# A change to a kernel

A Trainium2 kernel in raw Bass. Each change is traced through the code before it is run; then its result is given, and at the end why.

## The inputs

From the reference program:

~~~python
kernel_name = 'mk_conv_seq_d2_conv_nchw96_r4_490bd8'
~~~

The reference program's inputs, by name, type and shape:

~~~text
x: float32 [4, 24, 64, 64]
L0_conv_rpb_table: float32 [225, 3]
L0_conv_qkv_w: float32 [72, 24]
L0_conv_qkv_b: float32 [72]
L0_conv_proj_w: float32 [24, 24]
L0_conv_proj_b: float32 [24]
L0_conv_norm1_g: float32 [24]
L0_conv_norm1_b: float32 [24]
L0_conv_norm2_g: float32 [24]
L0_conv_norm2_b: float32 [24]
L0_conv_pin_w: float32 [126, 24]
L0_conv_dw_w: float32 [126, 1, 3, 3]
L0_conv_pout_w: float32 [24, 63]
L1_conv_w1: float32 [24, 24]
L1_conv_b1: float32 [24]
L1_conv_g1: float32 [24]
L1_conv_be1: float32 [24]
L1_conv_m1: float32 [24]
L1_conv_v1: float32 [24]
L1_conv_wg: float32 [48, 48]
L1_conv_bg: float32 [48]
L1_conv_gg: float32 [48]
L1_conv_beg: float32 [48]
L1_conv_mg: float32 [48]
L1_conv_vg: float32 [48]
L1_conv_w2: float32 [24, 48]
L1_conv_b2: float32 [24]
L1_conv_g2: float32 [24]
L1_conv_be2: float32 [24]
L1_conv_m2: float32 [24]
L1_conv_v2: float32 [24]
L1_conv_wf1: float32 [96, 24]
L1_conv_bf1: float32 [96]
L1_conv_wf2: float32 [24, 96]
L1_conv_bf2: float32 [24]
~~~

## The kernel

This version passes the check below. Parts that the changes do not touch are left out, as marked.

~~~python
from contextlib import ExitStack
import concourse.bass as bass
from concourse import mybir
F32 = mybir.dt.float32
F32R = mybir.dt.float32r
ALU = mybir.AluOpType
ACT = mybir.ActivationFunctionType
AX = mybir.AxisListType
B, C, H, W = 4, 24, 64, 64
NT = H * W
WS, SHIFT = 8, 4
NH, HD = 3, 8
HID = 63
BC = B * C
G2 = 2 * C
F4 = 4 * C
CH = 512
NCH = NT // CH
WT = WS * WS
NREG = 4
KX = BC + 1 + NREG
TOK = CH // 128
GR = TOK * B
TA, TB = 5, 4
# ... lines 25 to 34 stand in the diff
PACK_AT, _at = {}, 0
for _name, (_r, _c) in PACK.items():
# ... lines 37 to 43 stand in the diff
    scratch = nc.dram_tensor("scratch", [B, C * NT], F32, kind="Internal").ap()
    with ExitStack() as ctx:
        def sb(stack, name, shape, dt=F32):
            return stack.enter_context(nc.sbuf_tensor(name, shape, dt))
        def sem(name):
            return ctx.enter_context(nc.semaphore(name))
        psum = ctx.enter_context(nc.psum_tensor("psum", [128, 8 * 512], F32))
        def bank(n, cols=512):
            return psum[:, 512 * n:512 * n + cols]
# ... lines 53 to 60 stand in the diff
            r, c = PACK[name]
            a = PACK_AT[name]
            return pk[0:r, a + c0:a + (c if c1 is None else c1)]
        def vec(n):
            return wt("vecs", n, n + 1)
        att = ExitStack()
        xin = sb(att, "xin", [KX, NT])
        xtok = sb(att, "xtok", [128, NCH, GR * C])
        biasr = sb(att, "biasr", [128, 2, 2, NH * WT], F32R)
        posr = sb(att, "posr", [128, 128], F32R)
        cen = sb(att, "cen", [128, 2, GR, C])
        cen2 = sb(att, "cen2", [128, 2, GR, C])
        sqr = sb(att, "sqr", [128, 2, GR, C])
        sums = sb(att, "sums", [128, 2, GR])
        squares = sb(att, "squares", [128, 2, GR])
        var = sb(att, "var", [128, 2, GR])
        rstd = sb(att, "rstd", [128, 2, GR])
        power = sb(att, "power", [128, GR])
        xhat = sb(att, "xhat", [128, TOK, BC])
        gained = sb(att, "gained", [128, GR, C])
        ytok = sb(att, "ytok", [128, 2, GR, C])
        xs = sb(att, "xs", [KX, 2, CH])
        stq = sb(att, "stq", [128, 2, 2, WS, 128])
        kmv = sb(att, "kmv", [128, 2, WS, NH, WT])
        val = sb(att, "val", [128, 2, WS // 2, 2, 3, VW])
        diff = sb(att, "diff", [128, 2, 2, 2 * NH * WT])
        mx = sb(att, "mx", [128, 2, 2 * NH])
        pt = sb(att, "pt", [128, 2, 768])
        rz = sb(att, "rz", [128, 2, 12, 2])
        ot = sb(att, "ot", [128, 2, 2, 12, 16])
        mt = sb(att, "mt", [BC + 1, CH])
        x1s = sb(att, "x1s", [BC, 2, 8, W])
# ... lines 93 to 99 stand in the diff
        x2 = sb(last, "x2", [BC, NT])
        h = sb(last, "h", [BC, NT])
        hmin = sb(last, "hmin", [BC, 2, W])
        hpart = sb(last, "hpart", [BC, 2, 2, W])
        wmin = sb(last, "wmin", [BC, H, 2])
        near = sb(last, "near", [BC, 2, 8, W])
        xj = sb(last, "xj", [BC, 2, CH])
        gg = sb(last, "gg", [BC, 2, 2, CH])
        x3 = sb(last, "x3", [BC, 2, CH])
# ... lines 109 to 115 stand in the diff
        shift_made, shift_ready = sem("shift_made"), sem("shift_ready")
        sum_ready, cen_ready, sqr_ready, ssq_ready, var_ready, rstd_ready, xhat_ready, xs_turned, xs_ready = (
            sem(n) for n in ("sum_ready", "cen_ready", "sqr_ready", "ssq_ready", "var_ready", "rstd_ready",
                             "xhat_ready", "xs_turned", "xs_ready"))
        rows_ready = sem("rows_ready")
        x1_turned, sum2_ready, cen2_ready, sqr2_ready, ssq2_ready, var2_ready, rstd2_ready = (
# ... lines 122 to 127 stand in the diff
        scores_made, max_ready, diff_ready, turned, probs_ready, mixed = (
            sem(n) for n in ("scores_made", "max_ready", "diff_ready", "turned", "probs_ready", "mixed"))
        rz_ready, ot_ready, out_turned, mt_ready, projected, x1s_ready, x1_ready = (
            sem(n) for n in ("rz_ready", "ot_ready", "out_turned", "mt_ready", "projected", "x1s_ready", "x1_ready"))
        borders, stack_in, edged = sem("borders"), [sem(f"stack_in{j}") for j in range(2)], sem("edged")
        conv_made, gelu_ready, gated_ready = sem("conv_made"), sem("gelu_ready"), sem("gated_ready")
        pout_made, x2_ready, w1_made, h_ready = sem("pout_made"), sem("x2_ready"), sem("w1_made"), sem("h_ready")
        hpart_ready, hmin_ready = sem("hpart_ready"), sem("hmin_ready")
        near_ready, xj_ready, wg_made, gg_ready = (
            sem(n) for n in ("near_ready", "xj_ready", "wg_made", "gg_ready"))
        w2_made, x3_ready, wf1_made, gf_ready, wf2_made, yo_ready = (
            sem(n) for n in ("w2_made", "x3_ready", "wf1_made", "gf_ready", "wf2_made", "yo_ready"))
        stored = [sem(f"stored{par}") for par in range(2)]
        S1, T1, S2, T2, SG, TG, BF = 0, 1, 2, 3, 4, 5, 6
        R1, R2, RG = 9, 10, 11
        def col(n, rows=BC):
            return small[0:rows, n:n + 1]
        def wait(eng, s, count):
            if isinstance(count, int) and count <= 0:
                return
            eng.wait_ge(s, count)
        def chunk(buf, n):
            return buf[:, bass.ts(n, CH)]
# ... lines 151 to 194 stand in the diff
                sp.dma_start(out_rows[:, c * CH:(c + 1) * CH], yo[:, c % 2, :]).then_inc(stored[c % 2], 16)
            for par in range(2):
                sp.wait_ge(stored[par], 16 * NCH // 2)
        @block.gpsimd
        def _(pool):
            g = nc.gpsimd
            g.memset(stq[:], 0.0)
            g.memset(power[:], -0.5).then_inc(y_stored[0], 16 * B)
            g.memset(mt[:], 1.0).then_inc(y_stored[1], 16 * B)
            g.memset(val[:], 0.0).then_inc(zeroed, 1)
            pool.wait_ge(zeroed, 1)
            blocks = val[:, :, :, :, :, :].rearrange("k a t p n c -> k (a t p n) c")
            for x in range(2):
# ... lines 208 to 217 stand in the diff
            def second_norm(i, par):
                m = 2 * i + par
                pool.wait_ge(cen2_ready, m + 1)
                g.tensor_tensor(gained[:, :, :], cen2[:, par],
                                wt("gain2").unsqueeze(1).to_broadcast([128, GR, C]), ALU.mult)\
                    .then_inc(gained_ready, 1)
                root(1, m + 1, var2_ready, rstd2_ready)
                pool.wait_ge(norm2_ready, m + 1)
                pool.wait_ge(y_stored[par], 16 * B * (i + 1))
                g.tensor_tensor(ytok[:, par], cen2[:, par],
                                wt("shift2").unsqueeze(1).to_broadcast([128, GR, C]), ALU.add)\
# ... lines 229 to 242 stand in the diff
                    root(0, m + 3, var_ready, rstd_ready)
                if second:
                    second_norm(i - 1, par)
                if before:
                    keep_x1(m - 1, 1 - par)
# ... lines 248 to 252 left out
            step(3, 0, first=False)
            step(3, 1, first=False)
# ... lines 255 to 257 left out
            def sub_near(c, par):
                pool.wait_ge(near_ready, 2 * (c + 1))
                wait(pool, wg_made, c - 1)
                g.tensor_tensor(xj[:, par, :], chunk(h, c), near[:, par].rearrange("p r w -> p (r w)"),
                                ALU.subtract).then_inc(xj_ready, 1)
# ... lines 263 to 268 left out
        def _(pe):
            mm = nc.tensor.matmul
            def make_qk(m, par):
                pe.wait_ge(xs_ready, m + 1)
                wait(pe, rows_ready, m + 1)
                wait(pe, x1s_ready, m - 2)
                mm(bank(6), wt("wq"), xs[:, par, :], start=True, stop=True).then_inc(q_made, 1)
                mm(bank(7), wt("wk"), xs[:, par, :], start=True, stop=True).then_inc(k_made, 1)
# ... lines 277 to 284 left out
            def turn_xhat(m):
                pe.wait_ge(xhat_ready, m + 1)
                for k in range(TOK):
                    l = nc.tensor.transpose(bank(7)[0:BC, 128 * k:128 * k + 128], xhat[:, k, :], wt("eye"))
                l.then_inc(xs_turned, 1)
# ... lines 290 to 309 left out
            def turn(t, w0):
                pe.wait_ge(diff_ready, 2 * (t + 1))
                wait(pe, probs_ready, t)
                for p in range(2):
                    for k in range(3):
                        at = 384 * p + 128 * k
# ... lines 316 to 318 left out
            def mix(m, l, par):
                t = 4 * m + l
                if l == 0:
                    pe.wait_ge(val_ready, m + 1)
# ... lines 323 to 326 left out
                for p in range(2):
                    for k in range(3):
                        at, src = VW * (6 * (l % 2) + 3 * p + k), 384 * p + 128 * k
# ... lines 330 to 339 left out
            def project(m):
                pe.wait_ge(mt_ready, m + 1)
                src = mt[:, :].rearrange("k (t j q) -> k j t q", j=2, q=WT)
                dst = bank(6)[0:BC].rearrange("k (t e q) -> k e t q", e=2, q=WT)
                for e in range(2):
                    for j in range(2):
                        at = BC * (2 * e + j)
                        l = mm(dst[:, e], wt("wproj", at, at + BC), src[:, j], start=(j == 0), stop=(j == 1))
                l.then_inc(projected, 1)
            def attend(m, par, coming=True, after=True, before=True, second=True):
                for l in range(4):
                    t = 4 * m + l
                    if after or l < 3:
                        turn(t + 1, (2 * l + 2) % WS)
                    if after or l < 2:
# ... lines 355 to 359 left out
                    if l == 0 and after:
                        make_qk(m + 1, 1 - par)
                    if l == 1 and after:
                        make_v(m + 1, 1 - par)
                    if l == 2:
                        pe.wait_ge(val_ready, m + 2 if after else m + 1)
# ... lines 366 to 369 left out
                    if l == 3:
                        if before:
                            project(m - 1)
                        if coming:
                            if second:
# ... lines 375 to 394 stand in the diff
                attend(2 * i, 0)
                attend(2 * i + 1, 1)
            attend(6, 0, coming=False)
            attend(7, 1, coming=False, after=False)
            pe.wait_ge(cen2_ready, 6)
# ... lines 400 to 404 left out
            turn_x1(7, 1)
            pe.wait_ge(folded, 1)
            pe.wait_ge(cen2_ready, 8)
            for b in range(B):
                pe.wait_ge(edged, b + 1)
# ... lines 410 to 417 stand in the diff
                for u in range(4):
                    n = 4 * i + u
                    wait(pe, x2_ready, n - 3)
                    for p in range(2):
                        l = mm(bank(u)[0:BC], wt("pout", BC * p, BC * p + BC), chunk(gated[:, p, :], n),
                               start=(p == 0), stop=(p == 1))
                    l.then_inc(pout_made, 1)
                for u in range(4):
# ... lines 426 to 428 left out
                    mm(bank(4 + u)[0:BC], wt("w1"), chunk(x2, n), start=True, stop=True).then_inc(w1_made, 1)
            pe.wait_ge(h_ready, NCH)
            def grapher_in(c, par):
                pe.wait_ge(xj_ready, c + 1)
                wait(pe, gg_ready, 2 * c)
                for p in range(2):
                    cols = (BC * p, BC * p + BC)
                    mm(bank(p)[0:BC], wt("wgh", *cols), chunk(h, c), start=True, stop=False)
                    l = mm(bank(p)[0:BC], wt("wgx", *cols), xj[:, par, :], start=False, stop=True)
# ... lines 438 to 451 left out
            def mlp_out(c, par):
                pe.wait_ge(gf_ready, c + 1)
                wait(pe, yo_ready, c)
                for f in range(3):
                    l = mm(bank(6)[0:BC], wt("wf2", BC * f, BC * f + BC), gf[:, par, f, :],
                           start=(f == 0), stop=(f == 2))
                l.then_inc(wf2_made, 1)
            for f in range(3):
                l = mm(bank(7)[:, f:f + 1], wt("wf1", 128 * f, 128 * f + 128), col(T2), start=True, stop=True)
# ... lines 461 to 472 left out
                    mlp_in(c, par)
            grapher_out(7, 1)
            mlp_out(6, 0)
            mlp_in(7, 1)
            mlp_out(7, 1)
# ... lines 478 to 487 stand in the diff
                    wait(act, ssq_ready, m)
                a(sqr[:, k], (cen2 if k else cen)[:, par], ACT.Square).then_inc(done, 1)
            def take_xs(m, par):
                act.wait_ge(xs_turned, m + 1)
                wait(act, v1_made, m - 1)
                a(xs[0:BC, par, :], bank(7)[0:BC], ACT.Identity, bias=vec(V_N1B), scale=vec(V_N1G))\
                    .then_inc(xs_ready, 1)
            def take_qk(m, par):
                act.wait_ge(q_made, m + 1)
                wait(act, scores_made, WS * (m - 1))
                for b in range(B):
                    rows = slice(32 * b, 32 * b + 32)
                    l = a(stq[rows, par, b // 2, :, 64 * (b % 2):64 * (b % 2) + 64],
                          bank(6)[rows].rearrange("p (w t) -> p w t", t=WT), ACT.Copy,
                          scale=wt("scales", 3, 4)[rows])
                l.then_inc(stq_ready, 1)
                act.wait_ge(k_made, m + 1)
                for i in range(NH):
                    base = kmv[:, par, 0, i, :]
                    dst = bass.AP(base.tensor, base.offset, [
                        base.ap[0], [2 * NH * WT, WS // 2], [NH * WT + (NH - 1 - 2 * i) * WT, 2], [1, WT]])
                    l = a(dst, bank(7).rearrange("p (w e t) -> p w e t", e=2, t=WT), ACT.Copy,
                          scale=wt("scales", i, i + 1))
                l.then_inc(kmv_ready, 1)
            def take_v(m, par):
# ... lines 513 to 521 left out
                l.then_inc(val_ready, 1)
            def take_out(m):
                act.wait_ge(out_turned, m + 1)
                wait(act, projected, m)
                a(mt[0:BC, :], bank(6)[0:BC], ACT.Copy).then_inc(mt_ready, 1)
# ... lines 527 to 530 left out
            def attend(m, par, coming=True, after=True, before=True, second=True):
                for l in range(4):
                    if after or l < 3:
                        exps(4 * m + l + 1, (l + 1) % 2)
                    if l == 0 and after:
                        take_qk(m + 1, 1 - par)
                    if l == 1:
                        if coming:
                            square(0, m + 2, par, cen_ready, sqr_ready)
                        if after:
# ... lines 541 to 543 left out
                    if l == 3:
                        if second:
                            square(1, m - 2, par, cen2_ready, sqr2_ready)
                        if coming:
# ... lines 548 to 558 stand in the diff
            with act.Fori(1, 3) as i:
                attend(2 * i, 0)
                attend(2 * i + 1, 1)
            attend(6, 0, coming=False)
            attend(7, 1, coming=False, after=False)
# ... lines 564 to 573 stand in the diff
                    n = 4 * i + u
                    act.wait_ge(w1_made, n + 1)
                    a(chunk(h, n), bank(4 + u)[0:BC], ACT.Identity, bias=col(T1), scale=col(S1)).then_inc(h_ready, 1)
            def gelu_g(c, par):
                act.wait_ge(wg_made, c + 1)
                wait(act, w2_made, c - 1)
                for p in range(2):
                    a(gg[:, par, p, :], bank(p)[0:BC], ACT.Gelu, bias=col(TG), scale=col(SG)).then_inc(gg_ready, 1)
            def gelu_f(c, par):
                act.wait_ge(wf1_made, c + 1)
                wait(act, wf2_made, c - 1)
                for f in range(3):
                    l = a(gf[:, par, f, :], bank(3 + f), ACT.Gelu, bias=small[:, BF + f:BF + f + 1])
# ... lines 587 to 600 left out
        def _(dve):
            v = nc.vector
            def centre(k, m, par):
                if k == 0:
                    src = (xtok[:, m, :] if isinstance(m, int) else xtok[:, bass.ds(m, 1), :].rearrange(
                        "p a n -> p (a n)")).rearrange("p (g c) -> p g c", c=C)
                    wait(dve, xhat_ready, m - 1)
                    wait(dve, cen_ready, m)
                    summed, done, dst = sum_ready, cen_ready, cen[:, par]
                else:
                    src = bank(7)[:, 0:TOK * BC].rearrange("p (g c) -> p g c", c=C)
                    dve.wait_ge(x1_turned, m + 1)
                    if isinstance(m, int) and m >= 5:
                        dve.wait_ge(y_ready, m - 1)
                    summed, done, dst = sum2_ready, cen2_ready, cen2[:, par]
                v.tensor_reduce(sums[:, k, :], src, AX.X, ALU.add).then_inc(summed, 1)
                dve.wait_ge(summed, m + 1)
                v.scalar_tensor_tensor(dst, sums[:, k, :].unsqueeze(2).to_broadcast([128, GR, C]), -1.0 / C, src,
                                       ALU.mult, ALU.add).then_inc(done, 1)
            def variance(k, m):
                squared_, summed, done = ((sqr_ready, ssq_ready, var_ready), (sqr2_ready, ssq2_ready, var2_ready))[k]
                dve.wait_ge(squared_, m + 1)
                v.tensor_reduce(squares[:, k, :], sqr[:, k], AX.X, ALU.add).then_inc(summed, 1)
                dve.wait_ge(summed, m + 1)
                v.tensor_scalar(var[:, k, :], squares[:, k, :], 1.0 / C, LN_EPS, ALU.mult, ALU.add).then_inc(done, 1)
            def normalise(k, m, par):
                deviation = rstd[:, k, :].unsqueeze(2).to_broadcast([128, GR, C])
                if k == 0:
                    dve.wait_ge(rstd_ready, m + 1)
                    wait(dve, xs_turned, m)
                    v.tensor_tensor(xhat[:, :, :].rearrange("p k (b c) -> p (k b) c", c=C), cen[:, par],
                                    deviation, ALU.mult).then_inc(xhat_ready, 1)
                else:
# ... lines 634 to 677 stand in the diff
                for w in (w0, w0 + 1):
                    dve.wait_ge(scores_made, WS * m + w + 1)
                    v.tensor_reduce(mx[:, w % 2, :], by_head(w), AX.X, ALU.max).then_inc(max_ready, 1)
                wait(dve, turned, 4 * m + w0 // 2 - 1)
                for w in (w0, w0 + 1):
                    dve.wait_ge(max_ready, WS * m + w + 1)
                    dst = diff[:, (w0 // 2) % 2, :, NH * WT * (w % 2):NH * WT * (w % 2 + 1)]
                    v.tensor_tensor(dst.rearrange("p i (h k) -> p i h k", k=WT),
                                    by_head(w).rearrange("p (i h) k -> p i h k", i=2),
                                    mx[:, w % 2, :].rearrange("p (i h) -> p i h", i=2).unsqueeze(3)
                                    .to_broadcast([128, 2, NH, WT]), ALU.subtract).then_inc(diff_ready, 1)
            def divide(m, half, par):
                g = 2 * m + half
                dve.wait_ge(mixed, 2 * g + 2)
                o = bank(4 + half, 12 * VW).rearrange("p (n c) -> p n c", c=VW)
                v.reciprocal(rz[:, half], o[:, :, 4 * HD:4 * HD + 2]).then_inc(rz_ready, 1)
                dve.wait_ge(rz_ready, g + 1)
                wait(dve, out_turned, m - 1)
                for j in range(2):
                    rows = slice(64 * j, 64 * j + 64)
                    l = v.tensor_tensor(ot[rows, par, half].rearrange("p n (x d) -> p n x d", d=HD),
                                        o[rows, :, 2 * HD * j:2 * HD * j + 2 * HD]
                                        .rearrange("p n (x d) -> p n x d", d=HD),
                                        rz[rows, half].unsqueeze(3).to_broadcast([64, 12, 2, HD]), ALU.mult)
                l.then_inc(ot_ready, 1)
            def residual(m, par):
                dve.wait_ge(projected, m + 1)
                if isinstance(m, int) and m >= 5:
                    dve.wait_ge(x1_ready, m - 1)
                src = bank(6)[0:BC].rearrange("p (w r s) -> p w r s", r=WS, s=WS)
                add = chunk(xin[0:BC], m).rearrange("p (w r s) -> p w r s", r=WS, s=WS)
# ... lines 709 to 715 left out
            def copy_rows(m, par):
                wait(dve, v1_made, m - 1)
                v.tensor_copy(xs[BC:KX, par, :], chunk(xin[BC:KX], m)).then_inc(rows_ready, 1)
            def attend(m, par, coming=True, after=True, before=True, second=True):
                def ahead(l):
                    if after or l < 2:
                        subtract_max(m if l < 2 else m + 1, (2 * l + 4) % WS)
                ahead(0)
                if before:
                    divide(m - 1, 1, 1 - par)
                if coming:
                    centre(0, m + 2, par)
                ahead(1)
                if coming:
                    variance(0, m + 2)
                    copy_rows(m + 2, par)
                ahead(2)
                divide(m, 0, par)
                if coming:
                    normalise(0, m + 2, par)
                if second:
                    centre(1, m - 2, par)
                ahead(3)
                if second:
# ... lines 740 to 760 stand in the diff
            residual(7, 1)
            centre(1, 7, 1)
            variance(1, 7)
# ... lines 764 to 778 stand in the diff
                    u = NCH * b + c
# ... lines 780 to 787 stand in the diff
                part = hmin if n == 0 else hpart[:, n % 2]
                v.tensor_reduce(part[:, :, :], here.rearrange("p (r q w) -> p q w r", q=2, w=W), AX.X, ALU.min)\
                    .then_inc(hpart_ready, 1)
# ... lines 791 to 797 stand in the diff
                for u in range(4):
                    n = 4 * i + u
                    dve.wait_ge(pout_made, n + 1)
                    v.tensor_tensor(chunk(x2, n), bank(u)[0:BC],
                                    x1[:, 8 * n:8 * n + 8, :].rearrange("p r w -> p (r w)"), ALU.add)\
# ... lines 803 to 806 left out
            v.tensor_tensor(small[:, BF:BF + 3], bank(7)[:, 0:3], wt("bf1"), ALU.add).then_inc(shift_ready, 1)
            def nearest(c, par):
                wait(dve, xj_ready, c - 1)
                for q in range(2):
                    wm = wmin[:, bass.ts(c, 8), :].rearrange("p (r q) x -> p q r x", q=2)[:, q]
                    v.tensor_tensor(near[:, par].rearrange("p (r q) (w x) -> p q r w x", q=2, x=2)[:, q],
                                    hmin[:, q, :].rearrange("p (w x) -> p w x", x=2).unsqueeze(1)
                                    .to_broadcast([BC, 4, W // 2, 2]),
                                    wm.unsqueeze(2).to_broadcast([BC, 4, W // 2, 2]), ALU.min)\
                        .then_inc(near_ready, 1)
            def add_shortcut(c, par):
                dve.wait_ge(w2_made, c + 1)
                wait(dve, wf1_made, c - 1)
                v.scalar_tensor_tensor(x3[:, par, :], bank(2)[0:BC], col(S2), chunk(x2, c), ALU.mult, ALU.add)\
                    .then_inc(x3_ready, 1)
            def finish(i, par):
                dve.wait_ge(wf2_made, 2 * i + par + 1)
                wait(dve, stored[par], 16 * i)
                v.tensor_scalar(yo[:, par, :], bank(6)[0:BC], vec(V_BF2), None, ALU.add).then_inc(yo_ready, 1)
# ... lines 826 to 841 left out
def lay_out(a):
    import numpy as np
    f = np.float32
    img, half = np.arange(B), np.arange(2)
    def blocks(w, rows=None, cols=None):
        o, n = w.shape
        m = np.zeros((B * n, B * o), f)
# ... lines 849 to 859 stand in the diff
    for r in range(NREG):
        feat[1 + r] = region == r
    qkv_w, qkv_b = a["L0_conv_qkv_w"], a["L0_conv_qkv_b"]
    p = {n: np.zeros(shape, f) for n, shape in PACK.items()}
    for b in range(B):
        rows = slice(C * b, C * b + C)
        p["wq"][rows, 32 * b:32 * b + C] = qkv_w[0:C].T
        p["wk"][rows, 32 * b:32 * b + C] = qkv_w[C:2 * C].T
        p["wv"][rows, rows] = qkv_w[2 * C:].T
        p["wq"][BC, 32 * b:32 * b + C] = qkv_b[0:C]
        p["wk"][BC, 32 * b:32 * b + C] = qkv_b[C:2 * C]
        p["wv"][BC, rows] = qkv_b[2 * C:]
        for r in range(NREG):
            p["wq"][BC + 1 + r, 32 * b + C + r] = 1.0
            p["wk"][BC, 32 * b + C + r] = MASKED
            p["wk"][BC + 1 + r, 32 * b + C + r] = -MASKED
            p["scales"][32 * b + C + r, :] = 1.0
        for i in range(NH):
            p["scales"][32 * b + HD * i:32 * b + HD * i + HD, i] = 1.0
        p["scales"][32 * b:32 * b + C, 3] = HD ** -0.5
        pair, j = divmod(b, 2)
        for y, (odd, i) in enumerate(place for halves in PLACES for place in halves):
            at, to = 2 * C * pair + HD * y, BC * (2 * odd + j) + C * b
            p["wproj"][at:at + HD, to:to + C] = a["L0_conv_proj_w"][:, HD * i:HD * i + HD].T
        for odd in range(2):
# ... lines 885 to 892 left out
    at = (y[:, None] - y[None, :] + WS - 1) * (2 * WS - 1) + z[:, None] - z[None, :] + WS - 1
    p["rpb"][:] = a["L0_conv_rpb_table"][at].transpose(0, 2, 1).reshape(WT, NH * WT)
    p["posi"][:] = np.tile(np.eye(WT, dtype=f), (2, 2))
# ... lines 896 to 899 left out
    for n, name in enumerate(per_channel):
        p["vecs"][:, n] = np.tile(a[name], B)
    p["gain2"][:], p["shift2"][:] = a["L0_conv_norm2_g"], a["L0_conv_norm2_b"]
    p["vecs"][:, V_BNEPS] = BN_EPS
    for n, name in enumerate(["bg", "gg", "beg", "mg", "vg"]):
        p["vecs_g"][:, n] = np.tile(a["L1_conv_" + name], 2)
    p["bf1"][:] = np.tile(a["L1_conv_bf1"], B).reshape(3, 128).T
    pin, taps = a["L0_conv_pin_w"], a["L0_conv_dw_w"].reshape(2 * HID, 9)
    for part in range(2):
        outs, src = slice(64 * part, 64 * part + HID), slice(HID * part, HID * part + HID)
# ... lines 910 to 916 left out
    for n, (first, count) in enumerate(((0, TA), (TA, TB))):
# ... lines 918 to 920 left out
    pack = np.zeros((128, PACK_W), f)
    for n, (r, c) in PACK.items():
        pack[0:r, PACK_AT[n]:PACK_AT[n] + c] = p[n]
    tokens = x.reshape(BC, NT // 128, 128).transpose(2, 1, 0).reshape(128, -1)
# ... lines 925 to 935 left out
~~~

## The check

Each version is built for the chip and then run in the instruction-level simulator with its race detector on. The run must end, and the outputs must be finite and agree with the reference within bounds. A version can fail by a data race, a semaphore race, a deadlock, NaN or inf, wrong values, a read of memory that it has not written, or a refusal by the build. The simulator fills memory that was never written with NaN and refuses most reads of bytes that still belong to an earlier tile.

## Change 1, to the kernel above

~~~diff
--- before.py
+++ after.py
@@ -25,10 +25,11 @@
 MASKED = -100.0
 LN_EPS, BN_EPS = 1e-5, 1e-5
 PACK = {
-    "wq": (KX, 128), "wk": (KX, 128), "wv": (KX, BC), "scales": (128, 4),
-    "rpb": (WT, NH * WT), "posi": (128, 128), "eye": (128, 128),
-    "wproj": (BC + 1, 4 * BC), "vecs": (BC, 15), "gain2": (128, C), "shift2": (128, C), "edge": (C * TA, 4),
-    "vecs_g": (BC, 5), "bf1": (128, 3), "pin": (C * TA, 127), "dwa": (C * TA, 127), "dwb": (C * TB, 127),
+    "eye": (128, 128), "wq": (KX, 128), "wk": (KX, 128), "wv": (KX, BC), "scales": (128, 4),
+    "vecs": (BC, 15), "vecs_g": (BC, 5),
+    "rpb": (WT, NH * WT), "posi": (128, 128),
+    "wproj": (BC + 1, 4 * BC), "gain2": (128, C), "shift2": (128, C), "edge": (C * TA, 4),
+    "bf1": (128, 3), "pin": (C * TA, 128), "dwa": (C * TA, 128), "dwb": (C * TB, 128),
     "pout": (128, 2 * BC), "w1": (BC, BC), "wgh": (BC, 2 * BC), "wgx": (BC, 2 * BC),
     "w2": (BC, 2 * BC), "wf1": (BC, B * F4), "wf2": (128, 3 * BC),
 }
@@ -37,7 +38,9 @@
     PACK_AT[_name] = _at
     _at += _c
 PACK_W = _at
+PACK_LOADS = (0, PACK_AT["rpb"], PACK_AT["wproj"], PACK_W)
 (V_N1G, V_N1B, V_B1, V_G1, V_BE1, V_M1, V_V1, V_B2, V_G2, V_BE2, V_M2, V_V2, V_BF2, V_BNEPS) = range(14)
+EARLY = (H - SHIFT - WS) * W * C // NT
 PLACES = (((0, 0), (0, 1)), ((0, 2), (1, 2)), ((1, 1), (1, 0)))
 VW = 2 * 2 * HD + 2
 def build(nc, xw, xt, feat, pack, out):
@@ -53,8 +56,8 @@
         pk = sb(ctx, "pk", [128, PACK_W])
         x1 = sb(ctx, "x1", [BC, H, W])
         small = sb(ctx, "small", [128, 16])
-        wca = sb(ctx, "wca", [C * TA, 127])
-        wcb = sb(ctx, "wcb", [C * TB, 127])
+        wca = sb(ctx, "wca", [C * TA, 128])
+        wcb = sb(ctx, "wcb", [C * TB, 128])
         sta = sb(ctx, "sta", [C * TA, 2, NT])
         stb = sb(ctx, "stb", [C * TB, 2, NT])
         def wt(name, c0=0, c1=None):
@@ -93,7 +96,7 @@
         att.close()
         late = ExitStack()
         gated = sb(late, "gated", [128, 2, NT])
-        gel = sb(late, "gel", [HID, 4, CH])
+        gel = sb(late, "gel", [64, 4, CH])
         late.close()
         last = ExitStack()
         _gated = sb(last, "gated_below", [128, 2, NT])
@@ -109,7 +112,8 @@
         gf = sb(last, "gf", [128, 2, 3, CH])
         yo = sb(last, "yo", [BC, 2, CH])
         last.close()
-        pack_in, x_in, feat_in = sem("pack_in"), sem("x_in"), sem("feat_in")
+        first_x_in, x_in, channels_in, rows_in = (sem(n) for n in ("first_x_in", "x_in", "channels_in", "rows_in"))
+        first_in, bias_in, weights_in = sem("first_in"), sem("bias_in"), sem("weights_in")
         zeroed = sem("zeroed")
         bias_high, bias_ready = sem("bias_high"), sem("bias_ready")
         roots_ready, folding, folded = sem("roots_ready"), sem("folding"), sem("folded")
@@ -122,6 +126,7 @@
             sem(n) for n in ("x1_turned", "sum2_ready", "cen2_ready", "sqr2_ready", "ssq2_ready", "var2_ready",
                              "rstd2_ready"))
         gained_ready, norm2_ready, y_ready = sem("gained_ready"), sem("norm2_ready"), sem("y_ready")
+        wrap_stored = sem("wrap_stored")
         y_stored = [sem(f"y_stored{par}") for par in range(2)]
         q_made, k_made, stq_ready, kmv_ready = (sem(n) for n in ("q_made", "k_made", "stq_ready", "kmv_ready"))
         v0_made, v1_made, val_ready = sem("v0_made"), sem("v1_made"), sem("val_ready")
@@ -151,44 +156,61 @@
         def tap_range(t):
             off = (t // 3 - 1) * W + t % 3 - 1
             return max(0, -off), max(0, off), NT - abs(off)
+        def y_count(m):
+            return 16 * B * (m // 2 + 2)
+        def load_copies(queue, b, taps, c0, c1):
+            src = scratch[b].rearrange("(c n) -> c n", c=C)
+            for t in taps:
+                stack, k = (sta, t) if t < TA else (stb, t - TA)
+                d0, s0, n = tap_range(t)
+                queue.dma_start(stack[C * k + c0:C * k + c1, b % 2, d0:d0 + n], src[c0:c1, s0:s0 + n])\
+                    .then_inc(stack_in[b % 2], 16)
+        def stack_count(b):
+            return 16 * (TA + TB) * (b // 2 + 1 + (b % 2 == 0))
         block = ctx.enter_context(nc.Block())
         @block.sync
         def _(sp):
-            sp.dma_start(xtok[:, :, :].rearrange("p m n -> p (m n)"), xt).then_inc(x_in, 16)
-            sp.dma_start(pk[:, :], pack).then_inc(pack_in, 16)
-            sp.dma_start(xin[BC:KX, :], feat).then_inc(feat_in, 16)
-            sp.dma_start(xin[0:BC, :], xw).then_inc(feat_in, 16)
+            tokens = xtok[:, :, :].rearrange("p m n -> p (m n)")
+            two = 2 * GR * C
+            p0, p1, p2, p3 = PACK_LOADS
+            sp.dma_start(tokens[:, 0:two], xt[:, 0:two]).then_inc(first_x_in, 16)
+            sp.dma_start(pk[:, p0:p1], pack[:, p0:p1]).then_inc(first_in, 16)
+            sp.dma_start(xin[BC:KX, :], feat).then_inc(rows_in, 16)
+            sp.dma_start(pk[:, p1:p2], pack[:, p1:p2]).then_inc(bias_in, 16)
+            sp.dma_start(tokens[:, two:], xt[:, two:]).then_inc(x_in, 16)
+            sp.dma_start(pk[:, p2:p3], pack[:, p2:p3]).then_inc(weights_in, 16)
+            sp.dma_start(xin[0:BC, :], xw).then_inc(channels_in, 16)
             def store_y(m, par):
                 sp.wait_ge(y_ready, m + 1)
-                at = (8 * m + SHIFT) * W
-                parts = [(0, TOK, at)]
-                if isinstance(m, int) and m == NCH - 1:
-                    parts = [(0, TOK // 2, at), (TOK // 2, TOK // 2, 0)]
-                for k0, k, token in parts:
+                at = (8 * m - SHIFT) * W
+                parts = [(0, TOK, at, y_stored[par])]
+                if isinstance(m, int) and m == 0:
+                    parts = [(0, TOK // 2, NT + at, wrap_stored), (TOK // 2, TOK // 2, 0, y_stored[par])]
+                for k0, k, token, done in parts:
+                    if done is not wrap_stored and len(parts) > 1:
+                        sp.wait_ge(wrap_stored, 16 * B)
                     for b in range(B):
                         dst = scratch[b].rearrange("(t c) -> t c", c=C)[bass.ds(token, 128 * k), :]
                         sp.dma_start(dst.rearrange("(k p) c -> p k c", p=128),
                                      ytok[:, par].rearrange("p (k b) c -> p k b c", b=B)[:, k0:k0 + k, b, :])\
-                            .then_inc(y_stored[par], 16)
+                            .then_inc(done, 16)
             store_y(0, 0)
             store_y(1, 1)
             with sp.Fori(1, 3) as i:
                 store_y(2 * i, 0)
                 store_y(2 * i + 1, 1)
             store_y(6, 0)
+            sp.wait_ge(borders, 1)
+            sp.wait_ge(y_stored[0], y_count(6))
+            sp.wait_ge(y_stored[1], y_count(5))
+            load_copies(sp, 0, range(TA + TB), 0, EARLY)
             store_y(7, 1)
-            sp.wait_ge(borders, 1)
-            sp.wait_ge(y_stored[0], 16 * B * 5)
-            sp.wait_ge(y_stored[1], 16 * B * 6)
-            for b in range(B):
+            sp.wait_ge(y_stored[1], y_count(7))
+            load_copies(sp, 0, range(TA), EARLY, C)
+            for b in range(1, B):
                 if b >= 2:
                     sp.wait_ge(conv_made, NCH * (b - 1))
-                src = scratch[b].rearrange("(c n) -> c n", c=C)
-                for t in range(TA + TB):
-                    stack, k = (sta, t) if t < TA else (stb, t - TA)
-                    d0, s0, n = tap_range(t)
-                    sp.dma_start(stack[C * k:C * k + C, b % 2, d0:d0 + n], src[:, s0:s0 + n])\
-                        .then_inc(stack_in[b % 2], 16)
+                load_copies(sp, b, range(TA + TB), 0, C)
             out_rows = out.rearrange("b c h w -> (b c) (h w)")
             for c in range(NCH):
                 sp.wait_ge(yo_ready, c + 1)
@@ -208,10 +230,6 @@
                 l = g.memset(blocks[64 * x:64 * x + 64, :, 2 * 2 * HD + x:2 * 2 * HD + x + 1], 1.0)
             l.then_inc(zeroed, 1)
             pool.wait_ge(zeroed, 2)
-            for stack in (sta, stb):
-                g.memset(stack[:, :, 0:W + 1], 0.0)
-                l = g.memset(stack[:, :, NT - W - 1:NT], 0.0)
-            l.then_inc(borders, 1)
             def root(k, n, varied, done):
                 pool.wait_ge(varied, n)
                 g.tensor_tensor(rstd[:, k, :], var[:, k, :], power[:, :], ALU.pow).then_inc(done, 1)
@@ -229,14 +247,19 @@
                     .then_inc(y_ready, 1)
             def keep_x1(m, par):
                 pool.wait_ge(x1s_ready, m + 1)
-                r0 = 8 * m + SHIFT
-                if isinstance(m, int) and m == NCH - 1:
-                    g.tensor_copy(x1[:, r0:H, :], x1s[:, par, 0:H - r0])
-                    g.tensor_copy(x1[:, 0:SHIFT, :], x1s[:, par, H - r0:8]).then_inc(x1_ready, 1)
+                r0 = 8 * m - SHIFT
+                if isinstance(m, int) and m == 0:
+                    g.tensor_copy(x1[:, H - SHIFT:H, :], x1s[:, par, 0:SHIFT])
+                    g.tensor_copy(x1[:, 0:8 - SHIFT, :], x1s[:, par, SHIFT:8]).then_inc(x1_ready, 1)
                 else:
                     g.tensor_copy(x1[:, bass.ds(r0, 8), :], x1s[:, par]).then_inc(x1_ready, 1)
             root(0, 1, var_ready, rstd_ready)
             root(0, 2, var_ready, rstd_ready)
+            for stack in (sta, stb):
+                g.memset(stack[:, :, 0:W + 1], 0.0)
+                l = g.memset(stack[:, :, NT - W - 1:NT], 0.0)
+            l.then_inc(borders, 1)
+            pool.wait_ge(weights_in, 16)
             def step(i, par, first=True, before=True, second=True):
                 m = 2 * i + par
                 if first:
@@ -375,20 +398,20 @@
                                 pe.wait_ge(cen2_ready, m - 1)
                             turn_xhat(m + 2)
                     mix(m, l, par)
-            pe.wait_ge(pack_in, 16)
+            pe.wait_ge(first_in, 16)
             turn_xhat(0)
-            pe.wait_ge(xs_ready, 1)
-            turn_xhat(1)
-            pe.wait_ge(xs_ready, 2)
             pe.wait_ge(zeroed, 2)
             make_qk(0, 0)
             make_v(0, 0)
             pe.wait_ge(bias_ready, 1)
             scores(0, 0, 0)
             scores(0, 1, 0)
+            pe.wait_ge(val_ready, 1)
+            turn_xhat(1)
             turn(0, 0)
             scores(0, 2, 0)
             scores(0, 3, 0)
+            pe.wait_ge(weights_in, 16)
             attend(0, 0, before=False, second=False)
             attend(1, 1, second=False)
             with pe.Fori(1, 3) as i:
@@ -410,8 +433,8 @@
                 for c in range(NCH):
                     u = NCH * b + c
                     wait(pe, gated_ready, u - 3)
-                    mm(bank(u % 4)[0:127], wca[:, :], chunk(sta[:, b % 2], c), start=True, stop=False)
-                    mm(bank(u % 4)[0:127], wcb[:, :], chunk(stb[:, b % 2], c), start=False, stop=True)\
+                    mm(bank(u % 4), wca[:, :], chunk(sta[:, b % 2], c), start=True, stop=False)
+                    mm(bank(u % 4), wcb[:, :], chunk(stb[:, b % 2], c), start=False, stop=True)\
                         .then_inc(conv_made, 1)
             pe.wait_ge(gated_ready, B * NCH)
             for i in range(2):
@@ -478,10 +501,6 @@
         @block.scalar
         def _(act):
             a = nc.scalar.activation
-            act.wait_ge(pack_in, 16)
-            a(col(R1), vec(V_V1), ACT.Sqrt, bias=vec(V_BNEPS))
-            a(col(R2), vec(V_V2), ACT.Sqrt, bias=vec(V_BNEPS))
-            a(col(RG), wt("vecs_g", 4, 5), ACT.Sqrt, bias=vec(V_BNEPS)).then_inc(roots_ready, 1)
             def square(k, m, par, centred, done):
                 act.wait_ge(centred, m + 1)
                 if k == 0:
@@ -548,11 +567,15 @@
                             take_xs(m + 2, par)
             square(0, 0, 0, cen_ready, sqr_ready)
             square(0, 1, 1, cen_ready, sqr_ready)
+            act.wait_ge(first_in, 16)
+            a(col(R1), vec(V_V1), ACT.Sqrt, bias=vec(V_BNEPS))
+            a(col(R2), vec(V_V2), ACT.Sqrt, bias=vec(V_BNEPS))
+            a(col(RG), wt("vecs_g", 4, 5), ACT.Sqrt, bias=vec(V_BNEPS)).then_inc(roots_ready, 1)
             take_xs(0, 0)
-            take_xs(1, 1)
             act.wait_ge(zeroed, 2)
             take_qk(0, 0)
             take_v(0, 0)
+            take_xs(1, 1)
             exps(0, 0)
             attend(0, 0, before=False, second=False)
             attend(1, 1, second=False)
@@ -564,10 +587,12 @@
             square(1, 6, 0, cen2_ready, sqr2_ready)
             take_out(7)
             square(1, 7, 1, cen2_ready, sqr2_ready)
+            act.wait_ge(y_stored[1], y_count(7))
+            load_copies(act, 0, range(TA, TA + TB), EARLY, C)
             for u in range(B * NCH):
                 act.wait_ge(conv_made, u + 1)
                 wait(act, gated_ready, u - 3)
-                a(gel[:, u % 4, :], bank(u % 4)[0:HID], ACT.Gelu).then_inc(gelu_ready, 1)
+                a(gel[:, u % 4, :], bank(u % 4)[0:64], ACT.Gelu).then_inc(gelu_ready, 1)
             act.wait_ge(folded, 1)
             for i in range(2):
                 for u in range(4):
@@ -634,44 +659,6 @@
                     dve.wait_ge(rstd2_ready, m + 1)
                     dve.wait_ge(gained_ready, m + 1)
                     v.tensor_tensor(cen2[:, par], gained[:, :, :], deviation, ALU.mult).then_inc(norm2_ready, 1)
-            dve.wait_ge(x_in, 16)
-            for m in range(2):
-                centre(0, m, m)
-            variance(0, 0)
-            normalise(0, 0, 0)
-            variance(0, 1)
-            normalise(0, 1, 1)
-            dve.wait_ge(pack_in, 16)
-            v.tensor_copy(posr[:, :], wt("posi"))
-            for odd in range(2):
-                for i in range(NH):
-                    at = WT * (NH - 1 - i if odd else i)
-                    for p in range(2):
-                        l = v.tensor_copy(biasr[0:WT, odd, p, at:at + WT], wt("rpb", WT * i, WT * i + WT))
-            l.then_inc(bias_high, 1)
-            dve.wait_ge(bias_high, 1)
-            for odd in range(2):
-                for i in range(NH):
-                    at = WT * (NH - 1 - i if odd else i)
-                    for p in range(2):
-                        l = v.tensor_tensor(biasr[64:128, odd, p, at:at + WT], wt("rpb", WT * i, WT * i + WT),
-                                            biasr[0:WT, odd, p, at:at + WT].bitcast(F32), ALU.subtract)
-            l.then_inc(bias_ready, 1)
-            dve.wait_ge(roots_ready, 1)
-            v.reciprocal(small[0:BC, R1:RG + 1], small[0:BC, R1:RG + 1]).then_inc(folding, 1)
-            dve.wait_ge(folding, 1)
-            norms = ((S1, R1, vec(V_G1), vec(V_B1), vec(V_M1), vec(V_BE1), T1),
-                     (S2, R2, vec(V_G2), vec(V_B2), vec(V_M2), vec(V_BE2), T2),
-                     (SG, RG, wt("vecs_g", 1, 2), wt("vecs_g", 0, 1), wt("vecs_g", 3, 4), wt("vecs_g", 2, 3), TG))
-            for s, r, gain, b0, mean, beta, t in norms:
-                v.tensor_tensor(col(s), col(r), gain, ALU.mult)
-                l = v.tensor_tensor(col(t), b0, mean, ALU.subtract)
-            l.then_inc(folding, 1)
-            dve.wait_ge(folding, 2)
-            for s, r, gain, b0, mean, beta, t in norms:
-                l = v.scalar_tensor_tensor(col(t), col(t), col(s), beta, ALU.mult, ALU.add)
-            v.tensor_tensor(wca[:, :], wt("pin"), wt("dwa"), ALU.mult)
-            v.tensor_tensor(wcb[:, :], wt("pin")[0:C * TB], wt("dwb"), ALU.mult).then_inc(folded, 1)
             def subtract_max(m, w0):
                 def by_head(w):
                     return bank(w % 2, 2 * NH * WT).rearrange("p (g k) -> p g k", k=WT)
@@ -740,21 +727,60 @@
                     variance(1, m - 2)
                 if before:
                     residual(m - 1, 1 - par)
+                if not after:
+                    divide(m, 1, par)
                 if second:
                     normalise(1, m - 2, par)
-            dve.wait_ge(feat_in, 32)
+            dve.wait_ge(first_x_in, 16)
+            centre(0, 0, 0)
+            centre(0, 1, 1)
+            variance(0, 0)
+            dve.wait_ge(rows_in, 16)
             copy_rows(0, 0)
             copy_rows(1, 1)
+            dve.wait_ge(first_in, 16)
+            dve.wait_ge(bias_in, 16)
+            v.tensor_copy(posr[:, :], wt("posi"))
+            places = [(odd, p, WT * i, WT * (NH - 1 - i if odd else i))
+                      for odd in range(2) for i in range(NH) for p in range(2)]
+            for odd, p, src, at in places:
+                l = v.tensor_copy(biasr[0:WT, odd, p, at:at + WT], wt("rpb", src, src + WT))
+            l.then_inc(bias_high, 1)
+            normalise(0, 0, 0)
+            variance(0, 1)
+            dve.wait_ge(bias_high, 1)
+            for odd, p, src, at in places:
+                l = v.tensor_tensor(biasr[64:128, odd, p, at:at + WT], wt("rpb", src, src + WT),
+                                    biasr[0:WT, odd, p, at:at + WT].bitcast(F32), ALU.subtract)
+            l.then_inc(bias_ready, 1)
+            normalise(0, 1, 1)
             subtract_max(0, 0)
             subtract_max(0, 2)
+            dve.wait_ge(x_in, 16)
             attend(0, 0, before=False, second=False)
+            dve.wait_ge(weights_in, 16)
+            dve.wait_ge(channels_in, 16)
+            dve.wait_ge(roots_ready, 1)
+            v.reciprocal(small[0:BC, R1:RG + 1], small[0:BC, R1:RG + 1]).then_inc(folding, 1)
+            dve.wait_ge(folding, 1)
+            norms = ((S1, R1, vec(V_G1), vec(V_B1), vec(V_M1), vec(V_BE1), T1),
+                     (S2, R2, vec(V_G2), vec(V_B2), vec(V_M2), vec(V_BE2), T2),
+                     (SG, RG, wt("vecs_g", 1, 2), wt("vecs_g", 0, 1), wt("vecs_g", 3, 4), wt("vecs_g", 2, 3), TG))
+            for s, r, gain, b0, mean, beta, t in norms:
+                v.tensor_tensor(col(s), col(r), gain, ALU.mult)
+                l = v.tensor_tensor(col(t), b0, mean, ALU.subtract)
+            l.then_inc(folding, 1)
+            dve.wait_ge(folding, 2)
+            for s, r, gain, b0, mean, beta, t in norms:
+                l = v.scalar_tensor_tensor(col(t), col(t), col(s), beta, ALU.mult, ALU.add)
+            v.tensor_tensor(wca[:, :], wt("pin"), wt("dwa"), ALU.mult)
+            v.tensor_tensor(wcb[:, :], wt("pin")[0:C * TB], wt("dwb"), ALU.mult).then_inc(folded, 1)
             attend(1, 1, second=False)
             with dve.Fori(1, 3) as i:
                 attend(2 * i, 0)
                 attend(2 * i + 1, 1)
             attend(6, 0, coming=False)
             attend(7, 1, coming=False, after=False)
-            divide(7, 1, 1)
             centre(1, 6, 0)
             variance(1, 6)
             normalise(1, 6, 0)
@@ -764,15 +790,13 @@
             normalise(1, 7, 1)
             def edges(b):
                 j = b % 2
-                dve.wait_ge(stack_in[j], 16 * (TA + TB) * (b // 2 + 1))
+                dve.wait_ge(stack_in[j], stack_count(b))
                 for n, (stack, rows) in enumerate(((sta, C * TA), (stb, C * TB))):
                     image = stack[:, j].rearrange("k (h w) -> k h w", w=W)
                     for side, w in enumerate((0, W - 1)):
                         l = v.tensor_scalar(image[:, :, w:w + 1], image[:, :, w:w + 1],
                                             wt("edge", 2 * n + side, 2 * n + side + 1)[0:rows], None, ALU.mult)
                 l.then_inc(edged, 1)
-            v.memset(gated[:], 0.0).then_inc(hpart_ready, 1)
-            dve.wait_ge(hpart_ready, 1)
             edges(0)
             for b in range(B):
                 for c in range(NCH):
@@ -780,8 +804,8 @@
                     if c == NCH // 2 and b + 1 < B:
                         edges(b + 1)
                     dve.wait_ge(gelu_ready, u + 1)
-                    v.tensor_tensor(gated[64 * (b % 2):64 * (b % 2) + HID, b // 2, c * CH:(c + 1) * CH],
-                                    bank(u % 4)[64:64 + HID], gel[:, u % 4, :], ALU.mult).then_inc(gated_ready, 1)
+                    v.tensor_tensor(gated[64 * (b % 2):64 * (b % 2) + 64, b // 2, c * CH:(c + 1) * CH],
+                                    bank(u % 4)[64:128], gel[:, u % 4, :], ALU.mult).then_inc(gated_ready, 1)
             def parity_minima(n):
                 dve.wait_ge(h_ready, n + 1)
                 here = chunk(h, n)
@@ -791,7 +815,7 @@
                 v.tensor_reduce(wmin[:, 8 * n:8 * n + 8, :], here.rearrange("p (r x q) -> p r q x", q=2, x=W // 2),
                                 AX.X, ALU.min)
                 if n:
-                    dve.wait_ge(hpart_ready, n + 2)
+                    dve.wait_ge(hpart_ready, n + 1)
                     v.tensor_tensor(hmin[:, :, :], hmin[:, :, :], hpart[:, n % 2], ALU.min).then_inc(hmin_ready, 1)
                     dve.wait_ge(hmin_ready, n)
             for i in range(2):
@@ -849,11 +873,11 @@
         for b in range(B):
             m[n * b:n * b + n, o * b:o * b + o] = w.T
         return m
-    x = np.roll(a["x"], (-SHIFT, -SHIFT), axis=(2, 3))
+    x = np.roll(a["x"], (WS - SHIFT, -SHIFT), axis=(2, 3))
     x = x.reshape(BC, H // WS, WS, W // WS, WS).transpose(0, 1, 3, 2, 4).reshape(BC, NT)
     last_row = np.arange(H) >= H - SHIFT
     last_col = np.arange(W) >= W - SHIFT
-    region = (2 * last_row[:, None] + last_col[None, :]).reshape(H // WS, WS, W // WS, WS)
+    region = (2 * np.roll(last_row, WS)[:, None] + last_col[None, :]).reshape(H // WS, WS, W // WS, WS)
     region = region.transpose(0, 2, 1, 3).reshape(NT)
     feat = np.zeros((1 + NREG, NT), f)
     feat[0] = 1.0
~~~

### Trace

1. The hunks, in order.
- `PACK` is reordered; `pin`, `dwa`, `dwb` go from 127 to 128 columns. `PACK_LOADS` and `EARLY` are new.
- `wca`, `wcb` get 128 columns; `gel` gets 64 rows.
- Load semaphores are split; `wrap_stored` is added.
- sync: seven loads, a split `store_y`, and `load_copies` divided by channel.
- gpsimd: the `borders` memsets move after two `root` calls, a `weights_in` wait is added, `keep_x1` is shifted.
- PE: `turn_xhat(1)` moves after `val_ready`; the convolution writes 128 rows.
- scalar: roots move after the squares, `take_xs(1, 1)` after `take_v`; four loads are issued here.
- vector: startup reordered, folding after `attend(0)`, `divide(7,1)` inside `attend`, the `gated` memset removed, 64-row products, `hpart_ready` count lowered.
- `lay_out`: roll by `WS - SHIFT`, region rolled.

2. Pack. The new dictionary holds the same 24 names. Load 0 carries eye, wq, wk, wv, scales, vecs, vecs_g; load 1 rpb and posi; load 2 the rest. Can a reader come too early? PE waits `first_in` before `turn_xhat(0)` and `weights_in` before `attend(0)`, the first user of `wproj`. Scalar waits `first_in` before the roots, `scales` and `vecs`. Vector waits `first_in` and `bias_in` before `posi` and `rpb`, and `weights_in` before `pin`. Pool waits `weights_in` before `gain2`. Each is covered.

3. Input pieces. `two` = 768 columns are chunks 0 and 1, which `centre(0, 0, 0)` and `centre(0, 1, 1)` read after `first_x_in`. Chunk 2 is read in `attend(0)`, after `x_in`. `copy_rows` follows `rows_in`. `residual(0)` first runs in `attend(1)`, after `channels_in`. No read runs ahead of its load.

4. Geometry. Rolling rows by +4 makes chunk m hold original rows 8m-4 to 8m+3. Chunk 0 holds 60..63 then 0..3; `keep_x1` copies `x1s[:, par, 0:SHIFT]` to 60..63 and the rest to 0..3. Chunk 7 gives 52..59. The loop's chunks are never 0, so the integer branch suffices if the unprinted first steps pass integers, as their unrolled form suggests. `np.roll(last_row, WS)` is true at rolled rows 4..7, which are original rows 0..3, the old flagged set. Store 0 writes tokens 3840..4095 and 0..255; store 6 2816..3327; store 7 3328..3839. The whole of `scratch` is covered once.

5. Store counts. `y_stored[0]` starts at 64 from the pool and receives 64 for each of m = 0, 2, 4, 6: 320 = `y_count(6)`. `y_stored[1]` is 256 after m = 5 and 320 after m = 7, matching `y_count(5)` and `y_count(7)`. Could the wrapped half of store 0 still read `ytok` when pool overwrites it at m = 2? Pool waits for 128, and the second half is issued only behind `sp.wait_ge(wrap_stored, 16 * B)`, so 128 implies the wrapped half ended.

6. Early loads. `EARLY` = 52*64*24/4096 = 19 by floor. Channels 0..18 are flat elements below 77824; stores 0 to 6 cover 0..79871 apart from the high wrapped half. Store 7 begins at 79872, so its writes miss the early reads even in flight. The DMA page of the Trainium skill says DMAs on one queue are not ordered, so semaphores must carry it: sync waits 320 and 256 first, then 320 on parity 1 before channels 19..23.

7. Scalar's four loads wait only `y_stored[1]` at 320. Is `y_stored[0]` or `borders` missing? Store 7 was issued after sync had waited for `borders` and for `y_stored[0]` at 320, so its completion carries both.

8. Stack counts. Image 0: 9 early + 5 sync + 4 scalar = 18 DMAs, 288 = `stack_count(0)`. Image 2: 144 more, 432. Images 1 and 3: 144 and 288. Image 2's loads wait `conv_made` at 8, behind `edges(0)`, so no later increment can meet that wait of 288.

9. Startup cycle search. Vector: centre 0, centre 1, variance 0, rows, bias copies, `normalise(0)`, variance 1, bias low part, `normalise(1)`, maxima. Scalar's `square(0,1)` needs `ssq_ready` 1, given by variance 0. PE turns chunk 0, makes q, k and v, scores 0 and 1, waits `val_ready` 1, then turns chunk 1, needing `xhat_ready` 2. `normalise(0,1)` needs only `xs_turned` 1 and `rstd_ready` 2. `turn(0,0)` needs the first maxima, which need scores 0 and 1. Scalar does `take_v(0)` before `take_xs(1)`, the PE's order. No cycle shows; the bodies of `make_v`, `scores` and `exps` are left out.

10. Bank 7. `make_qk(0)` writes it after `xs_ready` 1, when scalar has read turn 0. `turn_xhat(1)` follows `val_ready` 1, behind `take_qk` and `take_v` in scalar order. `make_qk(1)` waits `xs_ready` 2. No two engines meet there.

11. Single buffers `var`, `rstd`, `xhat`. `variance(0,1)` follows `normalise(0,0)`, which waited `rstd_ready` 1, so pool has read `var`. `normalise(0,1)` waits `xs_turned` 1 before rewriting `xhat`. `variance(0,2)` comes after `rstd_ready` 2 was waited. Ordered.

12. `divide(7, 1, 1)` now precedes `normalise(1, 5, 1)`. It waits `mixed` 32, from the PE's last mix. Does that mix need norm 5? `project(6)` needs `take_out(6)`; `residual(6)` needs `x1_ready` 5, given in pool's step 5; scalar's `square(1,5)` needs `centre(1,5)`, earlier on vector. Nothing printed there needs `norm2_ready` 6.

13. Removed memset. Rows 63 and 127 of `gated` used to be zeroed by it. Now columns 63 and 127 of `pin` stay zero: `outs` covers 64*part to +62. So bank rows 63 and 127 are 0, gelu(0) times 0 is 0, and the four products write all 128 rows of both planes. Operands are one PSUM and one SBUF input at starts 64 and 0, with outputs at 0 or 64. `hpart_ready` loses one increment and the wait becomes n + 1; at n = 1 it needs 2, at n = 7 it needs 8. These agree.

14. Reused bytes. `gel` lies at 32768..40959 of the freed region, over `cen2` at 35328..38399. Pool's last read of `cen2` gives `y_ready` 8, hence store 7, hence scalar's own `y_stored[1]` wait before the first `gel` write. `gated` covers `xin`, `xtok`, `biasr`, `posr` and part of `cen`; its first write follows `gelu_ready`, behind the PE's attention and vector's own reads. The rows of `pk`, `wca` and `wcb` grow by 20 bytes in all, on a total near 205000 against about 212992.

15. Pool's later `borders` stays ahead of its only users, which wait on it directly or through store 7. Folding after `attend(0)` finishes long before the `folded` waits; `wca` and `wcb` take matching shapes of 120 and 96 rows by 128.

16. Weighing. No fault was found. The riskiest new access is the early read of `scratch` beside store 7, closed by the 77824 against 79872 bound and by `sp.wait_ge(y_stored[0], y_count(6))`. The remaining doubt is in the unprinted bodies. The forecast is a pass.

Verdict before the run: it passes the check (chance of passing: 86 in 100).

### Result

The version passed the check.

## Why change 1 passed

A near version deadlocked:

~~~text
DeadlockException: Deadlock detected!
simulate(): machine quiescent with 7 timeline(s) still parked — deadlock:
  Core 0: SP waits for PL, PL waits for SP.
  The program has branches, so an instruction said to be still to come may never run.
  Core 0: SP is stuck at I-60 (DMACopy, kernel.py:191): y_ready (Sem134) is 0 and must be >= 1. PL I-268 (TensorTensor, kernel.py:243) would add 1, but PL is stuck at it; 5 more instructions would add to it.
  Core 0: PL is stuck at I-268 (TensorTensor, kernel.py:243): y_stored0 (Sem135) is 64 and must be >= 128. SP I-60 (DMACopy, kernel.py:191) would add 16, but SP is stuck at it; 15 more instructions would add to it.
[cut]
~~~

From that version to this one (the hunks that bear on the fault; 2 others are left out):

~~~diff
--- before.py
+++ after.py
@@ -183,13 +184,15 @@
                 sp.wait_ge(y_ready, m + 1)
                 at = (8 * m - SHIFT) * W
-                parts = [(0, TOK, at)]
+                parts = [(0, TOK, at, y_stored[par])]
                 if isinstance(m, int) and m == 0:
-                    parts = [(0, TOK // 2, NT + at), (TOK // 2, TOK // 2, 0)]
-                for k0, k, token in parts:
+                    parts = [(0, TOK // 2, NT + at, wrap_stored), (TOK // 2, TOK // 2, 0, y_stored[par])]
+                for k0, k, token, done in parts:
+                    if done is not wrap_stored and len(parts) > 1:
+                        sp.wait_ge(wrap_stored, 16 * B)
                     for b in range(B):
                         dst = scratch[b].rearrange("(t c) -> t c", c=C)[bass.ds(token, 128 * k), :]
                         sp.dma_start(dst.rearrange("(k p) c -> p k c", p=128),
                                      ytok[:, par].rearrange("p (k b) c -> p k b c", b=B)[:, k0:k0 + k, b, :])\
-                            .then_inc(y_stored[par], 16)
+                            .then_inc(done, 16)
             store_y(0, 0)
             store_y(1, 1)
@@ -239,6 +242,5 @@
                 root(1, m + 1, var2_ready, rstd2_ready)
                 pool.wait_ge(norm2_ready, m + 1)
-                first = isinstance(i, int) and i == 0
-                pool.wait_ge(y_stored[par], 16 * B * (i + (1 if par or first else 2)))
+                pool.wait_ge(y_stored[par], 16 * B * (i + 1))
                 g.tensor_tensor(ytok[:, par], cen2[:, par],
                                 wt("shift2").unsqueeze(1).to_broadcast([128, GR, C]), ALU.add)\
~~~

The tightest place is the handshake over `ytok` between Pool and SP. `second_norm` increments `y_ready` only after its wait on `y_stored[par]`, and SP stores only after `y_ready`, so chunk 0's wait must be met by the start-up credit alone. `g.memset(power[:], -0.5).then_inc(y_stored[0], 16 * B)` supplies 64, and `16 * B * (i + 1)` asks for 64 at i = 0.

The near version put both halves of store 0 on `y_stored[0]`, making 128 for that store, and so asked `16 * B * (i + 2)` of even chunks unless `first` held. Its message shows Pool at 64 needing 128 while `y_ready` is 0, which is chunk 0 with `first` false. Likely `i - 1` there was a loop value and not an int: one stuck increment plus "5 more" makes six, which fits a two-chunk loop body and four unrolled chunks; the calls are left out.

Here the wrapped half counts on `wrap_stored`, so each store adds 64 to its parity's semaphore and one formula serves every trip. `sp.wait_ge(wrap_stored, 16 * B)` stands before the second half, so Pool's 128 at m = 2 still means that both halves have read `ytok`. The deciding rule, that a wait must be reachable from increments not behind it, comes from the code and the message.

On a chip. No chip run of this version is shown, and a pass in the simulator leaves that open.

The trace in hindsight. The forecast was right. Step 5 decided it: its 64 at the start, 64 per even store, and the wrapped half finished before the second is issued. It tested m = 2 but never wrote out m = 0, where 64 meets 64 and where the near version stopped.

Step 2 is false in "`attend(0)`, the first user of `wproj`": that call passes `before=False`, so `project` first runs in `attend(1)`; the wait is still early enough.

Step 4 guessed at the unprinted first Pool steps, step 9 rested on left-out bodies, and step 13 on unprinted lines that fill `pin`. The pass settles for the simulator the doubts about start-up order, the unprinted bodies and the early loads.

To carry over. When one store in a loop is split into two DMA groups, recount the buffer-reuse wait for the first trip against the start-up credit alone, including a first trip whose index is a loop value and not a Python int. Then check that the count reached still implies that both groups have finished reading.
